# A change to a kernel

A Trainium2 kernel in raw Bass. Each change is traced through the code before it is run; then its result is given, and at the end why.

## The inputs

From the reference program:

~~~python
kernel_name = 'mk_xattn_seq_d1_seqx_r2_9019f8'
~~~

The reference program's inputs, by name, type and shape:

~~~text
x: float32 [8, 1024, 1024]
ctx_2048: float32 [8, 64, 1024]
mask_BxS2_bf1: bool [8, 64]
L0_xattn_Wq: float32 [1024, 1024]
L0_xattn_Wk: float32 [1024, 1024]
L0_xattn_Wv: float32 [1024, 1024]
L0_xattn_Wo: float32 [1024, 1024]
L0_xattn_ln_gamma: float32 [1024]
L0_xattn_ln_beta: float32 [1024]
L0_xattn_gate: float32 [1]
~~~

## The kernel

This version passes the check below. Parts that the changes do not touch are left out, as marked.

~~~python
from contextlib import ExitStack
import concourse.bass as bass
from concourse import mybir
ALU = mybir.AluOpType
ACT = mybir.ActivationFunctionType
AX = mybir.AxisListType
F32 = mybir.dt.float32
F32R = mybir.dt.float32r
U8 = mybir.dt.uint8
P = 128
EPS = 1e-5
HEAD = 64
def xattn_kernel(nc, x, x_t, ctx_x, mask, wq_t, wk_t, wv_t, wo_t, gamma, beta, gate, out):
    rows, D = x.shape
    B, S = mask.shape
    T = rows // B
    TB = 512
    NBLK = T // TB
    NC = D // P
    UNITS = NBLK * NC
    TILES = T // P
    TPB = TB // P
    CT = B * S // P
    G = NC // 2
    GROUPS = TPB * 2
    WSLOTS = 4
    SCORES_LAG, TRANSPOSE_LAG, VALUES_LAG, STORE_LAG = 1, 2, 3, 4
    assert NBLK == 2 and NC == 8 and CT == 4 and B * S == TB
    k_scr = nc.dram_tensor("k_scratch", [P, NC, B * S], F32, kind="Internal").ap()
    vhi_scr = nc.dram_tensor("v_hi_scratch", [B * S, D], F32, kind="Internal").ap()
    vlo_scr = nc.dram_tensor("v_lo_scratch", [B * S, D], F32, kind="Internal").ap()
    ot_scr = nc.dram_tensor("o_t_scratch", [B * D, T], F32, kind="Internal").ap()
    with ExitStack() as ctx:
        def sb(name, shape, dt=F32):
            return ctx.enter_context(nc.sbuf_tensor(name, shape, dt))
        def sem(name):
            return ctx.enter_context(nc.semaphore(name))
        def sems(name, n):
            return [sem(f"{name}{i}") for i in range(n)]
        banks = ctx.enter_context(nc.psum_tensor("banks", [P, 8, 512], F32))
        w_hi = sb("w_hi", [P, NC, D], F32R)
        w_lo = sb("w_lo", [P, NC, D], F32R)
        act_in = sb("act_in", [P, NC, TB])
        act_hi = sb("act_hi", [P, 2, NC, TB], F32R)
        act_lo = sb("act_lo", [P, 2, NC, TB], F32R)
        w_stage = sb("w_stage", [P, WSLOTS, D])
        k_diag = sb("k_diag", [P, NC, P])
# ... lines 48 to 60 left out
        tanh_gate = sb("tanh_gate", [P, 1])
# ... lines 62 to 77 left out
        res = [probs[:, 0:2, :], probs[:, 2:4, :], q_t[:, :, :], o_t[:, :, :]]
        consts_in = sem("consts_in")
# ... lines 80 to 83 left out
        gate_ready = sem("gate_ready")
        ctx_in = sems("ctx_in", CT)
# ... lines 86 to 97 left out
        qo_lo_made = sem("qo_lo_made")
# ... lines 99 to 107 left out
        act_loaded = sems("act_loaded", NC)
        act_hi_made = sem("act_hi_made")
        act_lo_made = sem("act_lo_made")
        q_done = sem("q_done")
        q_copied = sem("q_copied")
        scores_done = sem("scores_done")
        masked = sem("masked")
# ... lines 115 to 120 left out
        p_transposed = sem("p_transposed")
        p_hi_made = sem("p_hi_made")
        p_lo_made = sem("p_lo_made")
        o_done = sem("o_done")
        o_copied = sem("o_copied")
        o_stored = sems("o_stored", 2)
        res_in = sems("res_in", 4)
        out_done = sem("out_done")
        out_added = sem("out_added")
        out_stored = sems("out_stored", 4)
        def wait(eng, s, value):
            if not isinstance(value, int) or value > 0:
                eng.wait_ge(s, value)
        def steps(b, lags):
            for j in range(UNITS):
                for stage, lag in lags:
                    ju = j - lag
                    if ju >= 0:
                        stage(b, ju)
                    elif not isinstance(b, int) or b > 0:
                        stage(b - 1, ju + UNITS)
        def all_batches(eng, lags, between=lambda j: None):
            steps(0, lags)
            with eng.Fori(1, B - 1) as b:
                steps(b, lags)
            steps(B - 1, lags)
            for j in range(max(lag for _, lag in lags)):
                for stage, lag in lags:
                    if j < lag:
                        stage(B - 1, j - lag + UNITS)
                between(j)
        WO_CHUNKS = {0: range(0, 3), 1: range(3, 6), 2: range(6, NC)}
        def weight_chunk(w):
            c = w % NC
            return (wk_t, wv_t, wq_t, wo_t)[w // NC][c * P:(c + 1) * P, :]
        def split_target(w):
            if NC <= w < 2 * NC:
                return ring_hi[:, w % WSLOTS, :], ring_lo[:, w % WSLOTS, :]
            return w_hi[:, w % NC, :], w_lo[:, w % NC, :]
        block = ctx.enter_context(nc.Block())
        @block.sync
        def _(sp):
            def load_weight(w):
                if w - WSLOTS >= 2 * NC:
                    sp.wait_ge(qo_lo_made, w - WSLOTS - 2 * NC + 1)
                else:
                    wait(sp, kv_lo_made, w - WSLOTS + 1)
                sp.dma_start(w_stage[:, w % WSLOTS, :], weight_chunk(w)).then_inc(w_in[w % WSLOTS], 16)
            def load_act(b, blk, c, src):
                sp.dma_start(act_in[:, c, :], src[bass.ds(b * D + c * P, P), blk * TB:(blk + 1) * TB]
                             ).then_inc(act_loaded[c], 16)
            def load_k(b, q):
                for h in range(2):
# ... lines 174 to 176 left out
            def load_v(b, q):
                for h in range(2):
                    r = slice(h * HEAD, (h + 1) * HEAD)
                    for diag, scr in ((v_diag_hi, vhi_scr), (v_diag_lo, vlo_scr)):
                        src = scr[bass.ds(b * S, S), 2 * q * P:(2 * q + 2) * P].rearrange(
                            "s (g e) -> s g e", g=2)[:, :, r]
                        sp.dma_start(diag[r, 2 * q:2 * q + 2, r].bitcast(F32), src).then_inc(v_in[q], 16)
# ... lines 184 to 204 left out
            def load_second_block(chunks):
                for c in chunks:
                    sp.wait_ge(act_lo_made, c + 1)
                    load_act(0, 1, c, x_t)
            load_second_block(range(0, NC // 2))
            for i in range(2 * CT):
                sp.wait_ge(v_lo_copied, i + 1)
                r, cols = slice(i // 2 * P, (i // 2 + 1) * P), slice(i % 2 * 512, (i % 2 + 1) * 512)
                sp.dma_start(vhi_scr[r, cols], v_out_hi[i]).then_inc(v_stored[i], 16)
                sp.dma_start(vlo_scr[r, cols], v_out_lo[i]).then_inc(v_stored[i], 16)
            load_second_block(range(NC // 2, NC))
            for s in v_stored:
# ... lines 217 to 219 left out
            for w in range(24, 24 + WSLOTS):
                load_weight(w)
            def store_o(b, j):
                u = b * UNITS + j
                sp.wait_ge(o_copied, u + 1)
                sp.dma_start(ot_scr[bass.ds(b * D + j % NC * P, P), j // NC * TB:(j // NC + 1) * TB],
                             o_t[:, j % 2, :]).then_inc(o_stored[j % 2], 16)
            def load_next_kv(b, j):
                if j < NC or j % 2 == 0 or (isinstance(b, int) and b == B - 1):
                    return
                sp.wait_ge(o_done, b * UNITS + j + 1)
                load_k(b + 1, (j - NC) // 2)
                load_v(b + 1, (j - NC) // 2)
            def load_block_after_next(b, j):
                blk, c = j // NC, j % NC
                sp.wait_ge(act_lo_made, (b * NBLK + blk + 1) * NC + c + 1)
                if isinstance(b, int) and b == B - 1:
                    sp.wait_ge(o_stored[c % 2], 16 * ((blk * NC + c) // 2 + 1))
                    load_act(0, blk, c, ot_scr)
                else:
                    load_act(b + 1, blk, c, x_t)
            all_batches(sp, [(load_block_after_next, 0), (store_o, STORE_LAG), (load_next_kv, STORE_LAG)],
                        lambda j: [load_weight(w) for w in {0: (28, 29, 30), 1: (31,)}.get(j, ())])
            for s in o_stored:
                sp.wait_ge(s, 16 * B * UNITS // 2)
            def load_res(b, j):
                v = b * TILES + j
                if isinstance(b, int) and b == 0 and j < 4:
                    sp.wait_ge(p_transposed, B * UNITS)
                else:
                    sp.wait_ge(out_stored[j % 4], 16 * (b * (TILES // 4) + j // 4))
                sp.dma_start(res[j % 4], x[bass.ds(v * P, P), :].rearrange("p (a n) -> p a n", a=2)
                             ).then_inc(res_in[j % 4], 16)
            def load_out_block(b, j):
                blk = j // TPB
                if isinstance(b, int) and b == B - 1:
                    return
                for c in (2 * (j % TPB), 2 * (j % TPB) + 1):
                    sp.wait_ge(act_lo_made, ((B + b) * NBLK + blk + 1) * NC + c + 1)
                    load_act(b + 1, blk, c, ot_scr)
            def store_out(b, j):
                v = b * TILES + j
                sp.wait_ge(out_added, v + 1)
                sp.dma_start(out[bass.ds(v * P, P), :].rearrange("p (a n) -> p a n", a=2), res[j % 4]
                             ).then_inc(out_stored[j % 4], 16)
            def out_batch(b):
                last = isinstance(b, int) and b == B - 1
                for j in range(TILES):
                    if j + 2 < TILES:
                        load_res(b, j + 2)
                    elif not last:
                        load_res(b + 1, j + 2 - TILES)
                    load_out_block(b, j)
                    store_out(b, j)
            load_res(0, 0)
            load_res(0, 1)
            out_batch(0)
# ... lines 277 to 279 left out
            for s in out_stored:
                sp.wait_ge(s, 16 * B * TILES // 4)
        @block.gpsimd
        def _(pool):
            nc.gpsimd.memset(ident[:], 0.0).then_inc(ident_zero, 1)
            pool.wait_ge(ident_zero, 1)
            nc.gpsimd.affine_select(out=ident[:], in_=ident[:], compare_op=ALU.not_equal, fill=1.0, base=0,
                                    pattern=[[-1, P]], channel_multiplier=1).then_inc(ident_made, 1)
            nc.gpsimd.memset(neg_half[:], -0.5).then_inc(ident_zero, 1)
            pool.wait_ge(ident_zero, 2)
            for i in range(CT):
                pool.wait_ge(var_added, i + 1)
                nc.gpsimd.tensor_tensor(rstd[:, i:i + 1], var_eps[:, i:i + 1], neg_half[:], ALU.pow
                                        ).then_inc(rstd_made, 1)
            for w in range(2 * NC):
                if w == NC:
                    nc.gpsimd.memset(k_diag[:], 0.0).then_inc(diag_zeroed, 1)
                    nc.gpsimd.memset(v_diag_hi[:].bitcast(F32), 0.0).then_inc(diag_zeroed, 1)
                    nc.gpsimd.memset(v_diag_lo[:].bitcast(F32), 0.0).then_inc(diag_zeroed, 1)
                hi, lo = split_target(w)
                pool.wait_ge(w_hi_made, w + 1)
                nc.gpsimd.tensor_tensor(lo, w_stage[:, w % WSLOTS, :], hi.bitcast(F32), ALU.subtract
                                        ).then_inc(kv_lo_made, 1)
            def split_lo(n, par, c):
                pool.wait_ge(act_hi_made, n * NC + c + 1)
                nc.gpsimd.tensor_tensor(act_lo[:, par, c, :], act_in[:, c, :], act_hi[:, par, c, :].bitcast(F32),
                                        ALU.subtract).then_inc(act_lo_made, 1)
            for c in range(NC):
                split_lo(0, 0, c)
            def normalise(b, j):
                u = b * UNITS + j
                pr = probs[:, j % 4, :].rearrange("p (g s) -> p g s", s=S)
                rec = row_rec[:, j % 2, :].unsqueeze(2).to_broadcast([P, GROUPS, S])
                pool.wait_ge(rec_done, u + 1)
                nc.gpsimd.tensor_tensor(pr, pr, rec, ALU.mult).then_inc(probs_done, 1)
            def split_next(b, j):
                split_lo(b * NBLK + j // NC + 1, (j // NC + 1) % 2, j % NC)
            all_batches(pool, [(split_next, 0), (normalise, TRANSPOSE_LAG)])
            def out_batch(b):
                for j in range(TILES):
                    blk = j // TPB
                    if isinstance(b, int) and b == B - 1 and blk == 1:
                        continue
                    for c in (2 * (j % TPB), 2 * (j % TPB) + 1):
                        split_lo((B + b) * NBLK + blk + 1, (blk + 1) % 2, c)
            with pool.Fori(0, B - 1) as b:
                out_batch(b)
            out_batch(B - 1)
        @block.scalar
        def _(act):
            def split_weight_hi(w):
                act.wait_ge(w_in[w % WSLOTS], 16 * (w // WSLOTS + 1))
                if NC + WSLOTS <= w < 2 * NC:
                    act.wait_ge(wv_used, w - NC - WSLOTS + 1)
                elif w == 2 * NC:
                    act.wait_ge(k_done, 2)
                nc.scalar.copy(split_target(w)[0], w_stage[:, w % WSLOTS, :]).then_inc(w_hi_made, 1)
            def split_hi(n, par, c):
                nc.scalar.copy(act_hi[:, par, c, :], act_in[:, c, :]).then_inc(act_hi_made, 1)
# ... lines 339 to 359 left out
            def split_first_block(chunks):
                for c in chunks:
                    act.wait_ge(act_loaded[c], 16)
                    act.wait_ge(wv_used, 5 + c // 2)
                    split_hi(0, 0, c)
            def copy_v_hi(banks_):
                for i in banks_:
                    nc.scalar.copy(v_out_hi[i].bitcast(F32R), banks[:, i, :]).then_inc(v_hi_copied, 1)
            split_first_block(range(0, NC - 2))
            act.wait_ge(wv_used, NC)
            act.wait_ge(qo_lo_made, NC)
            copy_v_hi(range(0, 1))
            split_first_block(range(NC - 2, NC))
            copy_v_hi(range(1, 2 * CT))
            def copy_q(b, j):
                u = b * UNITS + j
                act.wait_ge(q_done, u + 1)
                wait(act, scores_done, u - 1)
                nc.scalar.copy(q_t[:, j % 2, :], banks[:, j % 2, :]).then_inc(q_copied, 1)
            def split_next(b, j):
                n = b * NBLK + j // NC
                act.wait_ge(act_loaded[j % NC], 16 * (n + 2))
                if j % NC == 0:
                    if isinstance(b, int) and b == 0 and j == 0:
                        act.wait_ge(wv_used, NC)
                    else:
                        act.wait_ge(q_done, n * NC)
                split_hi(n + 1, (j // NC + 1) % 2, j % NC)
            def exponential(b, j):
                u = b * UNITS + j
                act.wait_ge(shifted, u + 1)
                nc.scalar.activation(probs[:, j % 4, :], probs[:, j % 4, :], ACT.Exp).then_inc(exp_done, 1)
            def split_p_hi(b, j):
# ... lines 393 to 397 left out
                nc.scalar.copy(p_hi[:, j % 2, :], banks[:, 4 + j % 2, :]).then_inc(p_hi_made, 1)
            def copy_o(b, j):
                u = b * UNITS + j
                act.wait_ge(o_done, u + 1)
                wait(act, o_stored[j % 2], b * (16 * UNITS // 2) + 16 * (j // 2))
                if isinstance(b, int) and b == 0 and j < 2:
                    act.wait_ge(v_stored[4 + j], 32)
                nc.scalar.copy(o_t[:, j % 2, :], banks[:, 6 + j % 2, :]).then_inc(o_copied, 1)
            def split_wo_hi(j):
                act.wait_ge(q_done, B * UNITS)
                for c in WO_CHUNKS.get(j, ()):
                    split_weight_hi(3 * NC + c)
            all_batches(act, [(copy_q, 1), (split_p_hi, VALUES_LAG), (split_next, 0),
                              (copy_o, STORE_LAG), (exponential, SCORES_LAG)], split_wo_hi)
            def out_batch(b):
                for j in range(TILES):
                    blk = j // TPB
                    if isinstance(b, int) and b == B - 1 and blk == 1:
                        continue
                    n = (B + b) * NBLK + blk
                    for c in (2 * (j % TPB), 2 * (j % TPB) + 1):
                        act.wait_ge(act_loaded[c], 16 * (n + 2))
                        if c == 0:
                            if isinstance(b, int) and b == 0 and j == 0:
                                act.wait_ge(q_done, B * UNITS)
                            else:
                                act.wait_ge(out_done, (b * NBLK + blk) * TPB)
                        split_hi(n + 1, (blk + 1) % 2, c)
            out_batch(0)
            with act.Fori(1, B - 1) as b:
                out_batch(b)
            out_batch(B - 1)
        @block.vector
        def _(dve):
            def normalise_context(i):
                dve.wait_ge(rstd_made, i + 1)
                nc.vector.tensor_scalar(ctx_n[:, i, :], ctx_n[:, i, :], mean_var[:, i, 0:1], rstd[:, i:i + 1],
                                        ALU.subtract, ALU.mult).then_inc(normed, 1)
            for i in range(CT):
                dve.wait_ge(ctx_in[i], 16)
# ... lines 438 to 447 left out
            def split_weight_lo(w):
                hi, lo = split_target(w)
                dve.wait_ge(w_hi_made, w + 1)
                nc.vector.tensor_tensor(lo, w_stage[:, w % WSLOTS, :], hi.bitcast(F32), ALU.subtract
                                        ).then_inc(qo_lo_made, 1)
            dve.wait_ge(consts_in, 64)
            for c in range(NC):
                dve.wait_ge(a_transposed, c + 1)
                if c >= 2:
                    dve.wait_ge(a_lo_made, c - 1)
                nc.vector.tensor_scalar(q_t[:, c % 2, :], banks[:, 4 + c % 4, :], gamma_s[:, c:c + 1], beta_s[:, c:c + 1],
                                        ALU.mult, ALU.add).then_inc(a_scaled, 1)
                dve.wait_ge(a_hi_made, c + 1)
                nc.vector.tensor_tensor(a_lo[:, c, :], q_t[:, c % 2, :], a_hi[:, c, :].bitcast(F32), ALU.subtract
# ... lines 462 to 479 left out
            def grouped(j):
                return probs[:, j % 4, :].rearrange("p (g s) -> p g s", s=S)
# ... lines 482 to 504 left out
            def shift(b, j):
                u = b * UNITS + j
                dve.wait_ge(max_done, u + 1)
                top = neg_max[:, j % 2, :].unsqueeze(2).to_broadcast([P, GROUPS, S])
                nc.vector.tensor_tensor(grouped(j), grouped(j), top, ALU.add).then_inc(shifted, 1)
            all_batches(dve, [(sum_rows, TRANSPOSE_LAG), (split_p_lo, VALUES_LAG), (invert_sums, TRANSPOSE_LAG),
                              (mask_scores, SCORES_LAG), (row_max, SCORES_LAG), (shift, SCORES_LAG)],
                        lambda j: [split_weight_lo(3 * NC + c) for c in WO_CHUNKS[j]])
            def out_batch(b):
                for j in range(TILES):
                    v = b * TILES + j
                    if isinstance(b, int) and b == 0 and j == 0:
                        dve.wait_ge(gate_ready, 1)
                    dve.wait_ge(out_done, v + 1)
                    dve.wait_ge(res_in[j % 4], 16 * (b * (TILES // 4) + j // 4 + 1))
                    k = 2 * (j % 4)
                    nc.vector.scalar_tensor_tensor(out=res[j % 4], in0=banks[:, k:k + 2, :], scalar=tanh_gate[:, 0:1],
                                                   in1=res[j % 4], op0=ALU.mult, op1=ALU.add).then_inc(out_added, 1)
            out_batch(0)
            with dve.Fori(1, B - 1) as b:
                out_batch(b)
            out_batch(B - 1)
        @block.tensor
        def _(pe):
            def product(to, w_parts, m_parts, first, last):
                (wh, wl), (mh, ml) = w_parts, m_parts
                pe.matmul(to, wl, mh, start=first, stop=False)
                pe.matmul(to, wh, ml, start=False, stop=False)
                return pe.matmul(to, wh, mh, start=False, stop=last)
# ... lines 534 to 570 left out
            def q_part(b, j, chunks):
                u, blk, p = b * UNITS + j, j // NC, j % NC
                n = b * NBLK + blk
                if 0 in chunks:
                    wait(pe, q_copied, u - 1)
                    if isinstance(b, int) and b == 0 and j < 2:
                        pe.wait_ge(v_lo_copied, j + 1)
                    if isinstance(b, int) and b == 0 and j == 0:
                        pe.wait_ge(qo_lo_made, NC)
                for c in chunks:
                    if p == 0:
                        pe.wait_ge(act_lo_made, n * NC + c + 1)
                    cols = slice(p * P, (p + 1) * P)
                    m = product(banks[:, j % 2, :], (w_hi[:, c, cols], w_lo[:, c, cols]),
# ... lines 585 to 587 left out
            def q_first(b, j):
                q_part(b, j, range(0, NC // 2))
            def q_second(b, j):
                q_part(b, j, range(NC // 2, NC))
# ... lines 592 to 614 left out
            def values(b, j):
                u, p = b * UNITS + j, j % NC
                pe.wait_ge(p_lo_made, u + 1)
                wait(pe, o_copied, u - 1)
                if isinstance(b, int) and b == 0 and j < 2:
                    pe.wait_ge(v_lo_copied, 7 + j)
# ... lines 621 to 624 left out
            def out_tile(b, j, chunks):
                v, blk, t = b * TILES + j, j // TPB, j % TPB
                n = (B + b) * NBLK + blk
                if 0 in chunks:
                    if isinstance(b, int) and b == 0 and j < 4:
                        pe.wait_ge((q_copied, masked, p_lo_made, o_copied)[j], B * UNITS)
                    else:
                        pe.wait_ge(out_added, v - 3)
                for c in chunks:
                    if t == 0:
                        pe.wait_ge(act_lo_made, n * NC + c + 1)
                    if isinstance(b, int) and b == 0 and j == 0:
                        pe.wait_ge(qo_lo_made, NC + c + 1)
                    rows_ = slice(t * P, (t + 1) * P)
                    for h in range(2):
                        cols = slice(h * 512, (h + 1) * 512)
                        m = product(banks[:, 2 * (j % 4) + h, :],
                                    (act_hi[:, blk, c, rows_], act_lo[:, blk, c, rows_]),
                                    (w_hi[:, c, cols], w_lo[:, c, cols]), c == 0, c == NC - 1)
                if NC - 1 in chunks:
                    m.then_inc(out_done, 1)
            all_batches(pe, [(q_first, 0), (scores, SCORES_LAG), (q_second, 0), (values, VALUES_LAG),
                             (transpose_p, TRANSPOSE_LAG)], lambda j: out_tile(0, 0, WO_CHUNKS[j]))
            def out_batch(b):
                for j in range(TILES):
                    if not (isinstance(b, int) and b == 0 and j == 0):
                        out_tile(b, j, range(NC))
            out_batch(0)
            with pe.Fori(1, B - 1) as b:
                out_batch(b)
            out_batch(B - 1)
def kernel(x, ctx_2048, mask_BxS2_bf1, L0_xattn_Wq, L0_xattn_Wk, L0_xattn_Wv, L0_xattn_Wo,
           L0_xattn_ln_gamma, L0_xattn_ln_beta, L0_xattn_gate):
    import numpy as np
    import concourse.bacc as bacc
    from concourse.bass_utils import run_bass_kernel_spmd
    x = np.asarray(x)
    b, t, d = x.shape
    def laid(a):
        return np.ascontiguousarray(a)
    arrays = {
        "x": laid(x.reshape(b * t, d)),
        "x_t": laid(x.transpose(0, 2, 1).reshape(b * d, t)),
        "ctx_x": laid(np.asarray(ctx_2048).reshape(-1, d)),
        "mask": laid(np.asarray(mask_BxS2_bf1)),
        "wq_t": laid(np.asarray(L0_xattn_Wq).T),
        "wk_t": laid(np.asarray(L0_xattn_Wk).T),
        "wv_t": laid(np.asarray(L0_xattn_Wv).T),
        "wo_t": laid(np.asarray(L0_xattn_Wo).T),
        "gamma": laid(np.asarray(L0_xattn_ln_gamma).reshape(-1, P).T),
        "beta": laid(np.asarray(L0_xattn_ln_beta).reshape(-1, P).T),
        "gate": laid(np.asarray(L0_xattn_gate)),
    }
    nc = bacc.Bacc("TRN2", target_bir_lowering=False, num_devices=1)
    args = [nc.dram_tensor(name, a.shape, mybir.dt.from_np(a.dtype), kind="ExternalInput").ap()
            for name, a in arrays.items()]
    out = nc.dram_tensor("out", (b * t, d), F32, kind="ExternalOutput").ap()
    xattn_kernel(nc, *args, out)
    r = run_bass_kernel_spmd(nc, [arrays], core_ids=[0])
    return r.results[0]["out"].reshape(b, t, d)
~~~

## The check

Each version is built for the chip and then run in the instruction-level simulator with its race detector on. The run must end, and the outputs must be finite and agree with the reference within bounds. A version can fail by a data race, a semaphore race, a deadlock, NaN or inf, wrong values, a read of memory that it has not written, or a refusal by the build. The simulator fills memory that was never written with NaN and refuses most reads of bytes that still belong to an earlier tile.

## Change 1, to the kernel above

~~~diff
--- before.py
+++ after.py
@@ -76,12 +76,15 @@
         v_out_lo = [probs[:, i, :] for i in range(4)] + [o_t[:, i, :] for i in range(2)] + \
                    [p_hi[:, i, :].bitcast(F32) for i in range(2)]
         res = [probs[:, 0:2, :], probs[:, 2:4, :], q_t[:, :, :], o_t[:, :, :]]
+        wo_sum = sb("wo_sum", [P, 2, TB])
+        neg_tanh_gate = sb("neg_tanh_gate", [P, 1])
         consts_in = sem("consts_in")
         ident_zero = sem("ident_zero")
         ident_made = sem("ident_made")
         diag_zeroed = sem("diag_zeroed")
         mask_step = sem("mask_step")
         gate_ready = sem("gate_ready")
+        gate_negated = sem("gate_negated")
         ctx_in = sems("ctx_in", CT)
         stats_made = sem("stats_made")
         mean_made = sem("mean_made")
@@ -95,7 +98,7 @@
         w_in = sems("w_in", WSLOTS)
         w_hi_made = sem("w_hi_made")
         kv_lo_made = sem("kv_lo_made")
-        qo_lo_made = sem("qo_lo_made")
+        wq_lo_made = sem("wq_lo_made")
         k_done = sem("k_done")
         wv_used = sem("wv_used")
         k_copied = sem("k_copied")
@@ -124,45 +127,100 @@
         o_done = sem("o_done")
         o_copied = sem("o_copied")
         o_stored = sems("o_stored", 2)
+        wo_in = sems("wo_in", NC)
+        wo_hi_made = sem("wo_hi_made")
+        wo_early_lo = sem("wo_early_lo")
+        wo_summed = sem("wo_summed")
+        wo_lo_made = sem("wo_lo_made")
+        o_block_in = sems("o_block_in", 2)
+        part_summed = sem("part_summed")
+        part_hi_made = sem("part_hi_made")
+        part_lo_made = sem("part_lo_made")
+        product_done = sem("product_done")
+        consumed = sem("consumed")
         res_in = sems("res_in", 4)
-        out_done = sem("out_done")
-        out_added = sem("out_added")
         out_stored = sems("out_stored", 4)
         def wait(eng, s, value):
             if not isinstance(value, int) or value > 0:
                 eng.wait_ge(s, value)
-        def steps(b, lags):
-            for j in range(UNITS):
+        def steps(b, lags, count):
+            for j in range(count):
                 for stage, lag in lags:
                     ju = j - lag
                     if ju >= 0:
                         stage(b, ju)
                     elif not isinstance(b, int) or b > 0:
-                        stage(b - 1, ju + UNITS)
-        def all_batches(eng, lags, between=lambda j: None):
-            steps(0, lags)
+                        stage(b - 1, ju + count)
+        def all_batches(eng, lags, between=lambda j: None, count=UNITS):
+            steps(0, lags, count)
             with eng.Fori(1, B - 1) as b:
-                steps(b, lags)
-            steps(B - 1, lags)
+                steps(b, lags, count)
+            steps(B - 1, lags, count)
             for j in range(max(lag for _, lag in lags)):
                 for stage, lag in lags:
                     if j < lag:
-                        stage(B - 1, j - lag + UNITS)
+                        stage(B - 1, j - lag + count)
                 between(j)
-        WO_CHUNKS = {0: range(0, 3), 1: range(3, 6), 2: range(6, NC)}
         def weight_chunk(w):
             c = w % NC
-            return (wk_t, wv_t, wq_t, wo_t)[w // NC][c * P:(c + 1) * P, :]
+            return (wk_t, wv_t, wq_t)[w // NC][c * P:(c + 1) * P, :]
         def split_target(w):
             if NC <= w < 2 * NC:
                 return ring_hi[:, w % WSLOTS, :], ring_lo[:, w % WSLOTS, :]
             return w_hi[:, w % NC, :], w_lo[:, w % NC, :]
+        PRODUCTS = {
+            1: (((0, 0), +1, (1, 1)), ((0, 0), +1, (1, 1)), (((0, 0), +1), ((1, 1), +1))),
+            2: (((1, 0), +1, (1, 1)), ((0, 0), 0, None), (((1, 0), +1), ((1, 1), -1))),
+            3: (((0, 0), 0, None), ((0, 1), -1, (1, 1)), (((0, 1), +1), ((1, 1), +1))),
+            4: (((1, 1), 0, None), ((1, 0), -1, (0, 0)), (((0, 0), +1), ((1, 0), +1))),
+            5: (((0, 0), +1, (0, 1)), ((1, 1), 0, None), (((0, 0), -1), ((0, 1), +1))),
+            6: (((1, 0), -1, (0, 0)), ((0, 0), +1, (0, 1)), (((1, 1), +1),)),
+            7: (((0, 1), -1, (1, 1)), ((1, 0), +1, (1, 1)), (((0, 0), +1),)),
+        }
+        ORDER = (2, 5, 3, 7, 4, 6, 1)
+        HC = NC // 2
+        PAIRS = T // (2 * P)
+        ITEMS = len(ORDER) * PAIRS
+        RING, PBANKS = 4, 7
+        CONSUME_LAG = 4
+        EARLY = 2 * HC
+        def items(b):
+            first = isinstance(b, int) and b == 0
+            tiles = [[0, 1], [2], [3]] if first else [[0], [1], [2], [3]]
+            return [(m, g) for group in tiles for m in ORDER for g in group]
+        def sums_before(b, k):
+            return sum(PRODUCTS[m][0][1] != 0 for m, _ in items(b)[:k])
+        SUMS = sums_before(0, ITEMS)
+        stage_pieces = w_stage[:].rearrange("p s (h t) -> p (s h) t", h=2)
+        o_block = [act_in[:], stage_pieces]
+        o_sum = k_diag[:].rearrange("p (s c) t -> p s c t", s=2)
+        def o_part(g, rc):
+            (r, c), tok = rc, (g % 2) * 2 * P
+            return o_block[g // 2][:, c * HC:(c + 1) * HC, tok + r * P:tok + (r + 1) * P]
+        def ring(k):
+            s = HC + k % RING
+            return (act_hi[:, 1, s, :].rearrange("p (c t) -> p c t", c=HC),
+                    act_lo[:, 1, s, :].rearrange("p (c t) -> p c t", c=HC))
+        def wo_parts(m):
+            if m in (2, 5):
+                r = slice(0, HC) if m == 2 else slice(HC, NC)
+                return act_hi[:, 0, r, :], act_lo[:, 0, r, :]
+            if m == 1:
+                return act_hi[:, 1, 0:HC, :], act_lo[:, 1, 0:HC, :]
+            q = 2 * (3, 7, 4, 6).index(m)
+            return (w_hi[:, q:q + 2, :].rearrange("p a (b n) -> p (a b) n", b=2),
+                    w_lo[:, q:q + 2, :].rearrange("p a (b n) -> p (a b) n", b=2))
+        WO_SUMS = {3: ((0, 2), (1, 1)), 7: ((0, 3), (1, 1)), 4: ((0, 3), (1, 2)), 6: ((1, 2), (0, 4)),
+                   1: ((0, 5), (1, 3))}
+        WO_LOADS = [(0, 1, (0, 0), None), (1, 1, (1, 1), None), (0, 2, (0, 1), None), (0, 3, (1, 0), 3),
+                    (1, 2, (0, 0), 7), (0, 4, (0, 1), 4), (1, 3, (1, 1), 6), (0, 5, (0, 0), 6)]
+        SUMMED = ORDER[2:]
         block = ctx.enter_context(nc.Block())
         @block.sync
         def _(sp):
             def load_weight(w):
                 if w - WSLOTS >= 2 * NC:
-                    sp.wait_ge(qo_lo_made, w - WSLOTS - 2 * NC + 1)
+                    sp.wait_ge(wq_lo_made, w - WSLOTS - 2 * NC + 1)
                 else:
                     wait(sp, kv_lo_made, w - WSLOTS + 1)
                 sp.dma_start(w_stage[:, w % WSLOTS, :], weight_chunk(w)).then_inc(w_in[w % WSLOTS], 16)
@@ -217,8 +275,18 @@
                 sp.wait_ge(s, 32)
             for q in range(G):
                 load_v(0, q)
-            for w in range(24, 24 + WSLOTS):
-                load_weight(w)
+            def load_wo(half, gen, rc, after):
+                r, c = rc
+                for i in range(HC):
+                    if after:
+                        sp.wait_ge(wo_summed, SUMMED.index(after) * HC + i + 1)
+                    elif gen == 2:
+                        sp.wait_ge(wo_early_lo, i + 1)
+                    sp.dma_start(stage_pieces[:, half * HC + i, :],
+                                 wo_t[(r * HC + i) * P:(r * HC + i + 1) * P, c * 512:(c + 1) * 512]
+                                 ).then_inc(wo_in[half * HC + i], 16)
+            load_wo(*WO_LOADS[0])
+            load_wo(*WO_LOADS[1])
             def store_o(b, j):
                 u = b * UNITS + j
                 sp.wait_ge(o_copied, u + 1)
@@ -232,6 +300,8 @@
                 load_v(b + 1, (j - NC) // 2)
             def load_block_after_next(b, j):
                 blk, c = j // NC, j % NC
+                if isinstance(b, int) and b == B - 1 and blk == 1:
+                    return
                 sp.wait_ge(act_lo_made, (b * NBLK + blk + 1) * NC + c + 1)
                 if isinstance(b, int) and b == B - 1:
                     sp.wait_ge(o_stored[c % 2], 16 * ((blk * NC + c) // 2 + 1))
@@ -239,46 +309,55 @@
                 else:
                     load_act(b + 1, blk, c, x_t)
             all_batches(sp, [(load_block_after_next, 0), (store_o, STORE_LAG), (load_next_kv, STORE_LAG)],
-                        lambda j: [load_weight(w) for w in {0: (28, 29, 30), 1: (31,)}.get(j, ())])
+                        lambda j: load_wo(*WO_LOADS[2]) if j == 0 else None)
             for s in o_stored:
                 sp.wait_ge(s, 16 * B * UNITS // 2)
-            def load_res(b, j):
-                v = b * TILES + j
-                if isinstance(b, int) and b == 0 and j < 4:
-                    sp.wait_ge(p_transposed, B * UNITS)
+            sp.wait_ge(p_transposed, B * UNITS)
+            def tile_rows(ap, b, g, r):
+                return ap[bass.ds((b * 2 * PAIRS + 2 * g + r) * P, P), :].rearrange("p (a n) -> p a n", a=2)
+            def load_res(b, g):
+                for r in range(2):
+                    t = 2 * (g % 2) + r
+                    src = tile_rows(x, b, g, r)
+                    wait(sp, out_stored[t], 16 * (2 * b + g // 2))
+                    sp.dma_start(res[t], src).then_inc(res_in[t], 16)
+            def store_out(b, g):
+                first = isinstance(b, int) and b == 0 and g < 2
+                to = [tile_rows(out, b, g, r) for r in range(2)]
+                sp.wait_ge(consumed, 2 * len(ORDER) if first else b * ITEMS + (g + 1) * len(ORDER))
+                for r in range(2):
+                    t = 2 * (g % 2) + r
+                    sp.dma_start(to[r], res[t]).then_inc(out_stored[t], 16)
+            def o_rows(b, blk):
+                return ot_scr[bass.ds(b * D, D), blk * TB:(blk + 1) * TB].rearrange("(c p) t -> p c t", p=P)
+            def out_batch(b):
+                src = o_rows(b, 1)
+                if isinstance(b, int) and b == 0:
+                    sp.wait_ge(wo_summed, len(SUMMED) * HC)
                 else:
-                    sp.wait_ge(out_stored[j % 4], 16 * (b * (TILES // 4) + j // 4))
-                sp.dma_start(res[j % 4], x[bass.ds(v * P, P), :].rearrange("p (a n) -> p a n", a=2)
-                             ).then_inc(res_in[j % 4], 16)
-            def load_out_block(b, j):
-                blk = j // TPB
-                if isinstance(b, int) and b == B - 1:
-                    return
-                for c in (2 * (j % TPB), 2 * (j % TPB) + 1):
-                    sp.wait_ge(act_lo_made, ((B + b) * NBLK + blk + 1) * NC + c + 1)
-                    load_act(b + 1, blk, c, ot_scr)
-            def store_out(b, j):
-                v = b * TILES + j
-                sp.wait_ge(out_added, v + 1)
-                sp.dma_start(out[bass.ds(v * P, P), :].rearrange("p (a n) -> p a n", a=2), res[j % 4]
-                             ).then_inc(out_stored[j % 4], 16)
-            def out_batch(b):
-                last = isinstance(b, int) and b == B - 1
-                for j in range(TILES):
-                    if j + 2 < TILES:
-                        load_res(b, j + 2)
-                    elif not last:
-                        load_res(b + 1, j + 2 - TILES)
-                    load_out_block(b, j)
-                    store_out(b, j)
+                    sp.wait_ge(part_lo_made, b * ITEMS)
+                sp.dma_start(o_block[1], src).then_inc(o_block_in[1], 16)
+                for g in range(2):
+                    store_out(b, g)
+                    load_res(b, g + 2)
+                if not (isinstance(b, int) and b == B - 1):
+                    src = o_rows(b + 1, 0)
+                    sp.wait_ge(part_lo_made, b * ITEMS + ITEMS // 2)
+                    sp.dma_start(o_block[0], src).then_inc(o_block_in[0], 16)
+                for g in range(2, PAIRS):
+                    store_out(b, g)
+                    if not (isinstance(b, int) and b == B - 1):
+                        load_res(b + 1, g - 2)
             load_res(0, 0)
             load_res(0, 1)
+            for load in WO_LOADS[3:]:
+                load_wo(*load)
             out_batch(0)
             with sp.Fori(1, B - 1) as b:
                 out_batch(b)
             out_batch(B - 1)
             for s in out_stored:
-                sp.wait_ge(s, 16 * B * TILES // 4)
+                sp.wait_ge(s, 16 * B * PAIRS // 2)
         @block.gpsimd
         def _(pool):
             nc.gpsimd.memset(ident[:], 0.0).then_inc(ident_zero, 1)
@@ -313,18 +392,51 @@
                 pool.wait_ge(rec_done, u + 1)
                 nc.gpsimd.tensor_tensor(pr, pr, rec, ALU.mult).then_inc(probs_done, 1)
             def split_next(b, j):
+                if isinstance(b, int) and b == B - 1 and j >= NC:
+                    k = j - NC
+                    hi, lo = wo_parts(ORDER[k // HC])
+                    pool.wait_ge(wo_hi_made, k + 1)
+                    nc.gpsimd.tensor_tensor(lo[:, k % HC, :], stage_pieces[:, k, :], hi[:, k % HC, :].bitcast(F32),
+                                            ALU.subtract).then_inc(wo_early_lo, 1)
+                    return
                 split_lo(b * NBLK + j // NC + 1, (j // NC + 1) % 2, j % NC)
-            all_batches(pool, [(split_next, 0), (normalise, TRANSPOSE_LAG)])
-            def out_batch(b):
-                for j in range(TILES):
-                    blk = j // TPB
-                    if isinstance(b, int) and b == B - 1 and blk == 1:
-                        continue
-                    for c in (2 * (j % TPB), 2 * (j % TPB) + 1):
-                        split_lo((B + b) * NBLK + blk + 1, (blk + 1) % 2, c)
-            with pool.Fori(0, B - 1) as b:
-                out_batch(b)
-            out_batch(B - 1)
+            def sum_o(b, k):
+                m, g = items(b)[k]
+                (one, sign, other), _, _ = PRODUCTS[m]
+                if sign == 0:
+                    return
+                n = sums_before(b, k)
+                if n >= 2 or not isinstance(b, int) or b > 0:
+                    bb, nn = (b, n - 2) if n >= 2 else (b - 1, n - 2 + SUMS)
+                    kk = max(i for i in range(ITEMS) if sums_before(bb, i) == nn
+                             and PRODUCTS[items(bb)[i][0]][0][1] != 0)
+                    pool.wait_ge(part_lo_made, bb * ITEMS + kk + 1)
+                if isinstance(b, int) and b == 0 and g < 2:
+                    if k == 0:
+                        for c in range(NC):
+                            pool.wait_ge(act_loaded[c], 16 * (B * NBLK + 1))
+                        pool.wait_ge(scores_done, B * UNITS)
+                elif k % len(ORDER) == 0:
+                    pool.wait_ge(o_block_in[g // 2], 16 * (b + (1 if g // 2 else 0)))
+                nc.gpsimd.tensor_tensor(o_sum[:, n % 2], o_part(g, one), o_part(g, other),
+                                        ALU.add if sign > 0 else ALU.subtract).then_inc(part_summed, 1)
+            def sum_wo(b, k):
+                if not (isinstance(b, int) and b == 0 and k % 2 == 0 and k // 2 < len(SUMMED)):
+                    return
+                m = SUMMED[k // 2]
+                (h1, gen1), (h2, gen2) = WO_SUMS[m]
+                for c in range(HC):
+                    n = k // 2 * HC + c
+                    pool.wait_ge(wo_in[h1 * HC + c], 16 * gen1)
+                    pool.wait_ge(wo_in[h2 * HC + c], 16 * gen2)
+                    wait(pool, wo_lo_made, n - 1)
+                    nc.gpsimd.tensor_tensor(wo_sum[:, n % 2, :], stage_pieces[:, h1 * HC + c, :],
+                                            stage_pieces[:, h2 * HC + c, :],
+                                            ALU.add if PRODUCTS[m][1][1] > 0 else ALU.subtract
+                                            ).then_inc(wo_summed, 1)
+            all_batches(pool, [(split_next, 0), (normalise, TRANSPOSE_LAG)], lambda j: sum_o(0, j))
+            all_batches(pool, [(lambda b, k: None if isinstance(b, int) and b == 0 and k < 2 else sum_o(b, k), 0),
+                               (sum_wo, 0)], count=ITEMS)
         @block.scalar
         def _(act):
             def split_weight_hi(w):
@@ -367,7 +479,7 @@
                     nc.scalar.copy(v_out_hi[i].bitcast(F32R), banks[:, i, :]).then_inc(v_hi_copied, 1)
             split_first_block(range(0, NC - 2))
             act.wait_ge(wv_used, NC)
-            act.wait_ge(qo_lo_made, NC)
+            act.wait_ge(wq_lo_made, NC)
             copy_v_hi(range(0, 1))
             split_first_block(range(NC - 2, NC))
             copy_v_hi(range(1, 2 * CT))
@@ -378,6 +490,14 @@
                 nc.scalar.copy(q_t[:, j % 2, :], banks[:, j % 2, :]).then_inc(q_copied, 1)
             def split_next(b, j):
                 n = b * NBLK + j // NC
+                if isinstance(b, int) and b == B - 1 and j >= NC:
+                    k = j - NC
+                    act.wait_ge(wo_in[k], 16)
+                    if k == 0:
+                        act.wait_ge(q_done, n * NC)
+                    nc.scalar.copy(wo_parts(ORDER[k // HC])[0][:, k % HC, :], stage_pieces[:, k, :]
+                                   ).then_inc(wo_hi_made, 1)
+                    return
                 act.wait_ge(act_loaded[j % NC], 16 * (n + 2))
                 if j % NC == 0:
                     if isinstance(b, int) and b == 0 and j == 0:
@@ -403,30 +523,33 @@
                 if isinstance(b, int) and b == 0 and j < 2:
                     act.wait_ge(v_stored[4 + j], 32)
                 nc.scalar.copy(o_t[:, j % 2, :], banks[:, 6 + j % 2, :]).then_inc(o_copied, 1)
-            def split_wo_hi(j):
-                act.wait_ge(q_done, B * UNITS)
-                for c in WO_CHUNKS.get(j, ()):
-                    split_weight_hi(3 * NC + c)
+            def split_o_hi(b, k):
+                m, g = items(b)[k]
+                (one, sign, _), _, _ = PRODUCTS[m]
+                if isinstance(b, int) and b == 0 and k < RING:
+                    act.wait_ge(q_done, B * UNITS)
+                else:
+                    act.wait_ge(product_done, b * ITEMS + k - RING + 1)
+                n = sums_before(b, k)
+                if sign:
+                    act.wait_ge(part_summed, b * SUMS + n + 1)
+                    src = o_sum[:, n % 2]
+                else:
+                    act.wait_ge(part_summed, b * SUMS + n)
+                    src = o_part(g, one)
+                nc.scalar.copy(ring(k)[0], src).then_inc(part_hi_made, 1)
+            def split_wo_hi(b, k):
+                if not (isinstance(b, int) and b == 0 and k % 2 == 0 and k // 2 < len(SUMMED)):
+                    return
+                for c in range(HC):
+                    n = k // 2 * HC + c
+                    act.wait_ge(wo_summed, n + 1)
+                    nc.scalar.copy(wo_parts(SUMMED[k // 2])[0][:, c, :], wo_sum[:, n % 2, :]).then_inc(wo_hi_made, 1)
             all_batches(act, [(copy_q, 1), (split_p_hi, VALUES_LAG), (split_next, 0),
-                              (copy_o, STORE_LAG), (exponential, SCORES_LAG)], split_wo_hi)
-            def out_batch(b):
-                for j in range(TILES):
-                    blk = j // TPB
-                    if isinstance(b, int) and b == B - 1 and blk == 1:
-                        continue
-                    n = (B + b) * NBLK + blk
-                    for c in (2 * (j % TPB), 2 * (j % TPB) + 1):
-                        act.wait_ge(act_loaded[c], 16 * (n + 2))
-                        if c == 0:
-                            if isinstance(b, int) and b == 0 and j == 0:
-                                act.wait_ge(q_done, B * UNITS)
-                            else:
-                                act.wait_ge(out_done, (b * NBLK + blk) * TPB)
-                        split_hi(n + 1, (blk + 1) % 2, c)
-            out_batch(0)
-            with act.Fori(1, B - 1) as b:
-                out_batch(b)
-            out_batch(B - 1)
+                              (copy_o, STORE_LAG), (exponential, SCORES_LAG)],
+                        lambda j: split_o_hi(0, j) if j < 3 else None)
+            all_batches(act, [(lambda b, k: None if isinstance(b, int) and b == 0 and k < 3 else split_o_hi(b, k), 0),
+                              (split_wo_hi, 0)], count=ITEMS)
         @block.vector
         def _(dve):
             def normalise_context(i):
@@ -449,7 +572,7 @@
                 hi, lo = split_target(w)
                 dve.wait_ge(w_hi_made, w + 1)
                 nc.vector.tensor_tensor(lo, w_stage[:, w % WSLOTS, :], hi.bitcast(F32), ALU.subtract
-                                        ).then_inc(qo_lo_made, 1)
+                                        ).then_inc(wq_lo_made, 1)
             dve.wait_ge(consts_in, 64)
             for c in range(NC):
                 dve.wait_ge(a_transposed, c + 1)
@@ -507,23 +630,44 @@
                 dve.wait_ge(max_done, u + 1)
                 top = neg_max[:, j % 2, :].unsqueeze(2).to_broadcast([P, GROUPS, S])
                 nc.vector.tensor_tensor(grouped(j), grouped(j), top, ALU.add).then_inc(shifted, 1)
+            def split_o_lo(b, k):
+                m, g = items(b)[k]
+                (one, sign, _), _, _ = PRODUCTS[m]
+                hi, lo = ring(k)
+                dve.wait_ge(part_hi_made, b * ITEMS + k + 1)
+                src = o_sum[:, sums_before(b, k) % 2] if sign else o_part(g, one)
+                nc.vector.tensor_tensor(lo, src, hi.bitcast(F32), ALU.subtract).then_inc(part_lo_made, 1)
             all_batches(dve, [(sum_rows, TRANSPOSE_LAG), (split_p_lo, VALUES_LAG), (invert_sums, TRANSPOSE_LAG),
                               (mask_scores, SCORES_LAG), (row_max, SCORES_LAG), (shift, SCORES_LAG)],
-                        lambda j: [split_weight_lo(3 * NC + c) for c in WO_CHUNKS[j]])
-            def out_batch(b):
-                for j in range(TILES):
-                    v = b * TILES + j
-                    if isinstance(b, int) and b == 0 and j == 0:
-                        dve.wait_ge(gate_ready, 1)
-                    dve.wait_ge(out_done, v + 1)
-                    dve.wait_ge(res_in[j % 4], 16 * (b * (TILES // 4) + j // 4 + 1))
-                    k = 2 * (j % 4)
-                    nc.vector.scalar_tensor_tensor(out=res[j % 4], in0=banks[:, k:k + 2, :], scalar=tanh_gate[:, 0:1],
-                                                   in1=res[j % 4], op0=ALU.mult, op1=ALU.add).then_inc(out_added, 1)
-            out_batch(0)
-            with dve.Fori(1, B - 1) as b:
-                out_batch(b)
-            out_batch(B - 1)
+                        lambda j: split_o_lo(0, j))
+            dve.wait_ge(gate_ready, 1)
+            nc.vector.tensor_scalar(neg_tanh_gate[:], tanh_gate[:], -1.0, None, ALU.mult).then_inc(gate_negated, 1)
+            dve.wait_ge(gate_negated, 1)
+            def split_wo_lo(b, k):
+                if not (isinstance(b, int) and b == 0 and k % 2 == 0 and k // 2 < len(SUMMED)):
+                    return
+                hi, lo = wo_parts(SUMMED[k // 2])
+                for c in range(HC):
+                    n = k // 2 * HC + c
+                    dve.wait_ge(wo_hi_made, EARLY + n + 1)
+                    nc.vector.tensor_tensor(lo[:, c, :], wo_sum[:, n % 2, :], hi[:, c, :].bitcast(F32), ALU.subtract
+                                            ).then_inc(wo_lo_made, 1)
+            def consume(b, k):
+                m, g = items(b)[k]
+                dve.wait_ge(product_done, b * ITEMS + k + 1)
+                wait(dve, consumed, b * ITEMS + k)
+                if m == ORDER[0]:
+                    for r in range(2):
+                        dve.wait_ge(res_in[2 * (g % 2) + r], 16 * (2 * b + g // 2 + 1))
+                uses = PRODUCTS[m][2]
+                for (r, c), sign in uses:
+                    to = res[2 * (g % 2) + r][:, c, :]
+                    by = tanh_gate if sign > 0 else neg_tanh_gate
+                    last = nc.vector.scalar_tensor_tensor(out=to, in0=banks[:, k % PBANKS, :], scalar=by[:, 0:1],
+                                                          in1=to, op0=ALU.mult, op1=ALU.add)
+                last.then_inc(consumed, 1)
+            all_batches(dve, [(lambda b, k: None if isinstance(b, int) and b == 0 and k < 3 else split_o_lo(b, k), 0),
+                              (split_wo_lo, 0), (consume, CONSUME_LAG)], count=ITEMS)
         @block.tensor
         def _(pe):
             def product(to, w_parts, m_parts, first, last):
@@ -576,7 +720,7 @@
                     if isinstance(b, int) and b == 0 and j < 2:
                         pe.wait_ge(v_lo_copied, j + 1)
                     if isinstance(b, int) and b == 0 and j == 0:
-                        pe.wait_ge(qo_lo_made, NC)
+                        pe.wait_ge(wq_lo_made, NC)
                 for c in chunks:
                     if p == 0:
                         pe.wait_ge(act_lo_made, n * NC + c + 1)
@@ -622,37 +766,29 @@
                     pe.wait_ge(v_in[p // 2], 64 * b + 64)
                 product(banks[:, 6 + j % 2, :], (v_diag_hi[:, p, :], v_diag_lo[:, p, :]),
                         (p_hi[:, j % 2, :], p_lo[:, j % 2, :]), True, True).then_inc(o_done, 1)
-            def out_tile(b, j, chunks):
-                v, blk, t = b * TILES + j, j // TPB, j % TPB
-                n = (B + b) * NBLK + blk
-                if 0 in chunks:
-                    if isinstance(b, int) and b == 0 and j < 4:
-                        pe.wait_ge((q_copied, masked, p_lo_made, o_copied)[j], B * UNITS)
-                    else:
-                        pe.wait_ge(out_added, v - 3)
-                for c in chunks:
-                    if t == 0:
-                        pe.wait_ge(act_lo_made, n * NC + c + 1)
-                    if isinstance(b, int) and b == 0 and j == 0:
-                        pe.wait_ge(qo_lo_made, NC + c + 1)
-                    rows_ = slice(t * P, (t + 1) * P)
-                    for h in range(2):
-                        cols = slice(h * 512, (h + 1) * 512)
-                        m = product(banks[:, 2 * (j % 4) + h, :],
-                                    (act_hi[:, blk, c, rows_], act_lo[:, blk, c, rows_]),
-                                    (w_hi[:, c, cols], w_lo[:, c, cols]), c == 0, c == NC - 1)
-                if NC - 1 in chunks:
-                    m.then_inc(out_done, 1)
+            def out_product(b, k):
+                m, g = items(b)[k]
+                first = isinstance(b, int) and b == 0
+                if first and k < PBANKS:
+                    pe.wait_ge((q_copied, q_copied, masked, masked, p_lo_made, p_lo_made, o_copied)[k], B * UNITS)
+                else:
+                    pe.wait_ge(consumed, b * ITEMS + k - PBANKS + 1)
+                pe.wait_ge(part_lo_made, b * ITEMS + k + 1)
+                o_hi, o_lo = ring(k)
+                w_hi_, w_lo_ = wo_parts(m)
+                for c in range(HC):
+                    if first and g == 0:
+                        if m in SUMMED:
+                            pe.wait_ge(wo_lo_made, SUMMED.index(m) * HC + c + 1)
+                        else:
+                            pe.wait_ge(wo_early_lo, ORDER.index(m) * HC + c + 1)
+                    last = product(banks[:, k % PBANKS, :], (o_hi[:, c, :], o_lo[:, c, :]),
+                                   (w_hi_[:, c, :], w_lo_[:, c, :]), c == 0, c == HC - 1)
+                last.then_inc(product_done, 1)
             all_batches(pe, [(q_first, 0), (scores, SCORES_LAG), (q_second, 0), (values, VALUES_LAG),
-                             (transpose_p, TRANSPOSE_LAG)], lambda j: out_tile(0, 0, WO_CHUNKS[j]))
-            def out_batch(b):
-                for j in range(TILES):
-                    if not (isinstance(b, int) and b == 0 and j == 0):
-                        out_tile(b, j, range(NC))
-            out_batch(0)
-            with pe.Fori(1, B - 1) as b:
-                out_batch(b)
-            out_batch(B - 1)
+                             (transpose_p, TRANSPOSE_LAG)], lambda j: out_product(0, j))
+            all_batches(pe, [(lambda b, k: None if isinstance(b, int) and b == 0 and k < 3 else out_product(b, k), 0)],
+                        count=ITEMS)
 def kernel(x, ctx_2048, mask_BxS2_bf1, L0_xattn_Wq, L0_xattn_Wk, L0_xattn_Wv, L0_xattn_Wo,
            L0_xattn_ln_gamma, L0_xattn_ln_beta, L0_xattn_gate):
     import numpy as np
~~~

### Trace

1. The diff, hunk by hunk.
 - New SBUF: `wo_sum` [P,2,512] and `neg_tanh_gate` [P,1]. New semaphores: `gate_negated`, `wo_in`, `wo_hi_made`, `wo_early_lo`, `wo_summed`, `wo_lo_made`, `o_block_in`, `part_*`, `product_done`, `consumed`. `qo_lo_made` becomes `wq_lo_made`; `out_done` and `out_added` go.
 - `steps`/`all_batches` gain `count`. Tables `PRODUCTS`, `ORDER`, `WO_SUMS` and `WO_LOADS` describe a seven-product scheme.
 - Views: `stage_pieces` over `w_stage`, `o_block` over `act_in` and `w_stage`, `o_sum` over `k_diag`, ring and Wo parts over `act_hi`/`act_lo`/`w_hi`/`w_lo`.
 - sync: Wo and o-block loads, residual loads and stores by pairs of tiles.
 - gpsimd: early Wo lo parts, `sum_o`, `sum_wo`. scalar: early Wo hi, `split_o_hi`, `split_wo_hi`. vector: `split_o_lo`, `split_wo_lo`, `consume`. tensor: `out_product` over banks 0 to 6.

2. Is the algebra right? In `PRODUCTS`, product 1 is (A00+A11)(B00+B11), 2 is (A10+A11)B00, 3 is A00(B01-B11), 4 is A11(B10-B00), 5 is (A00+A01)B11, 6 is (A10-A00)(B00+B01), 7 is (A01-A11)(B10+B11). The uses give C00=1+4-5+7, C01=3+5, C10=2+4, C11=1-2+3+6, which is the Strassen identity. `WO_SUMS` against `WO_LOADS`: 3 takes half 0 generation 2 (B01) and half 1 generation 1 (B11); 7 and 4 share generation 3 of half 0 (B10); 6 and 1 also match. The values are as intended.

3. Do the first Wo loads overwrite live Wq data? `load_wo(*WO_LOADS[0])` has no wait of its own, since `after` is None and `gen` is 1. The sync queue has earlier passed `sp.wait_ge(v_lo_copied, i + 1)` up to 8. Scalar starts `copy_v_hi` only after `act.wait_ge(wq_lo_made, NC)`. The v lo code between them is left out, but it subtracts the hi part. The removed `load_weight(24..)` waits thus look covered through that chain.

4. Reuse of `act_hi[:, 0]` by early pieces: scalar at (B-1, j=8) waits `q_done, n * NC` with n=2B-1, so every q of the even block is done. Gpsimd follows on `wo_hi_made, k + 1`. Ordered.

5. Batch sizes: T=1024, so PAIRS=4, ITEMS=28, and five of the seven products need an o sum, so SUMS=20. 28 divides by 7 and by 4, so bank and ring indices agree across batches. In batch 0, `items(0)` begins (2,0), (2,1), (5,0), (5,1), (3,0), (3,1). Later batches differ in their first 14 items only, so lagged stages with b-1 see the same last items.

6. The tails of the first `all_batches` on each engine decide which early items run there. `between(j)` runs for `range(max(lag ...))`:
 - gpsimd: lags 0 and `TRANSPOSE_LAG`=2, so j=0,1, giving `sum_o(0,0)` and `sum_o(0,1)`.
 - scalar: max lag 4 with `if j < 3`, giving `split_o_hi(0,0..2)`.
 - vector: max lag `VALUES_LAG`=3, giving `split_o_lo(0,0..2)`.
 - tensor: max lag 3, giving `out_product(0,0..2)`.
 The second loops skip k<2 on gpsimd and k<3 on the others, so each item runs once. The open question is whether item 2, whose sum lies in gpsimd's second loop, arrives in time for the three tails that need it.

7. Items 0 and 1. `sum_o(0,0)` waits `act_loaded[c], 16 * (B * NBLK + 1)`; each chunk is loaded 2B times from x and once from `ot_scr`, which meets it. It also waits `scores_done, B * UNITS`, met by the tail scores. Scalar then sees `part_summed` 1, vector `part_hi_made` 1. Item 1 is the same with 2. These pass.

8. Item 2 is (m=5, g=0). `PRODUCTS[5][0]` is `((0, 0), +1, (0, 1))`, so sign is 1, and `sums_before(0, 2)` is 2. Scalar runs `act.wait_ge(part_summed, b * SUMS + n + 1)`, that is 3. Only the third `sum_o` on gpsimd brings `part_summed` to 3, at k=2 of its second `all_batches`.

9. What does gpsimd do before that? The second loop's stages per k are `sum_o` (None for k<2), then `sum_wo`. At k=0, `sum_wo(0, 0)` runs: k%2==0, m=`SUMMED[0]`=3, four pieces.
 - c=0: n=0, `wait(pool, wo_lo_made, n - 1)` has value -1, no wait.
 - c=1: n=1, value 0, no wait.
 - c=2: n=2, value 1, a real wait for `wo_lo_made` to reach 1.
 - c=3 would wait for 2.
 Gpsimd therefore stands at c=2 of k=0, ahead of `sum_o(0,2)`, until `wo_lo_made` is 1.

10. Who increments `wo_lo_made`? Only `split_wo_lo` on vector, in its second `all_batches` at k=0. Before that, vector issues its first loop's tail, whose `between(2)` is `split_o_lo(0, 2)` with `dve.wait_ge(part_hi_made, b * ITEMS + k + 1)`, value 3. `part_hi_made` 3 comes from scalar's `split_o_hi(0, 2)`, held in step 8. Moreover `split_wo_lo` needs `wo_hi_made` at `EARLY + n + 1`=9, and scalar makes that in `split_wo_hi`, also behind `split_o_hi(0, 2)`.

11. The cycle: gpsimd waits for `wo_lo_made` 1 (vector); vector waits for `part_hi_made` 3 (scalar); scalar waits for `part_summed` 3 (gpsimd, behind its own wait). Could one engine run past its wait? The queues of Scalar, Vector and GpSimd are strict FIFO by the Trainium skill's PSUM page, so no later instruction overtakes. Could B alter it? All three places are batch 0 items in straight code, and none depends on B. The left-out bodies cannot increment the three new semaphores, since every new name enters in a diff line.

12. Remaining places. `o_block[0]` is reloaded after `part_lo_made` at b*28+14, when both groups of that block are read. `o_block[1]` waits `wo_summed` 20 in batch 0. `out_product` takes a bank after `consumed` k-6, so item k-7 is consumed. `wo_sum` adds 4096 bytes per partition; the total cannot be formed from the printed lines. `scalar_tensor_tensor` reads one PSUM input, which is legal. None of these is met before the stop.

13. Weighing: the cycle of step 11 arises on every schedule as the attention phase drains, before product 2 and before any output store. A deadlock is the forecast; no earlier race or wrong value was found.

Verdict before the run: it deadlocks (chance of passing: 3 in 100).

### Result

The version deadlocked.

~~~text
DeadlockException: Deadlock detected!
simulate(): machine quiescent with 9 timeline(s) still parked — deadlock:
  Core 0: DVE waits for ACT, ACT waits for PL, PL waits for DVE.
  The program has branches, so an instruction said to be still to come may never run.
  Core 0: DVE is stuck at I-3791 (TensorTensor, kernel.py:639): part_hi_made (Sem194) is 2 and must be >= 3. ACT I-2537 (TensorCopy, kernel.py:540) would add 1, but ACT is stuck at it; 81 more instructions would add to it.
  Core 0: ACT is stuck at I-2537 (TensorCopy, kernel.py:540): part_summed (Sem193) is 2 and must be >= 3. PL I-1446 (TensorTensor, kernel.py:421) would add 1, but comes 3 instructions after I-1440, where PL is stuck; 57 more instructions would add to it.
  Core 0: PL is stuck at I-1440 (TensorTensor, kernel.py:433): wo_lo_made (Sem190) is 0 and must be >= 1. DVE I-3796 (TensorTensor, kernel.py:653) would add 1, but comes 3 instructions after I-3791, where DVE is stuck; 19 more instructions would add to it.
  Core 0: PE is stuck at I-7106 (EventSemaphore, just before kernel.py:675): part_lo_made (Sem195) is 2 and must be >= 3. DVE I-3791 (TensorTensor, kernel.py:639) would add 1, but DVE is stuck at it; 81 more instructions would add to it.
  Core 0: SP is stuck at I-796 (DMACopy, kernel.py:293): o_copied (Sem176) is 127 and must be >= 128. ACT I-2540
~~~

## Trying a fix

Steps 8 to 11 found this ring: DVE at `part_hi_made` 2 of 3, ACT at `part_summed` 2 of 3, PL at `wo_lo_made` 0 of 1. The message is cut after SP's line. A repair must put `sum_o(0, 2)` ahead of `sum_wo(0, 0)`, matching the other engines' tails.

~~~diff
--- before.py
+++ after.py
@@ -435,6 +435,7 @@
                                             ALU.add if PRODUCTS[m][1][1] > 0 else ALU.subtract
                                             ).then_inc(wo_summed, 1)
-            all_batches(pool, [(split_next, 0), (normalise, TRANSPOSE_LAG)], lambda j: sum_o(0, j))
-            all_batches(pool, [(lambda b, k: None if isinstance(b, int) and b == 0 and k < 2 else sum_o(b, k), 0),
+            all_batches(pool, [(split_next, 0), (normalise, TRANSPOSE_LAG)],
+                        lambda j: [sum_o(0, k) for k in ((0,), (1, 2))[j]])
+            all_batches(pool, [(lambda b, k: None if isinstance(b, int) and b == 0 and k < 3 else sum_o(b, k), 0),
                                (sum_wo, 0)], count=ITEMS)
         @block.scalar
~~~

Item 2's sum needs only `part_lo_made` 1, which vector's tail supplies at j=0, and it now follows the last `normalise`. Each sum still runs once, so `part_summed` keeps its counts. From k=3 on, every Wo sum needs only earlier steps of the other engines. The main risk is a fault hidden so far: the first of the two writes in `consume` carries no increment, and `consume` has never run. The order of waits looks sound. Chance of passing: 77 in 100.

The patched version passed the check.

The run confirms that `sum_o(0, 2)` ahead of `sum_wo(0, 0)` cures the deadlock; the patched version was not run on a chip. It adds one small order: gpsimd's first Wo sum now follows that sum. "A repair must" is too strong: two-item tails on scalar, vector and tensor would also break the ring. "only earlier steps" is false: a step's last two Wo sums wait for lo parts of that same step. The message breaks off inside SP's line, not after it.

## Why change 1 failed

The rule is that in-order engines must not wait in a ring: each engine's program order and the three waits, all in the code, decide the case. Before the change, gpsimd's output phase waited only for scalar's `act_hi_made`, so it had no wait of its own on vector there. The Trainium skill's PSUM page gives these queues as strict FIFO, so a chip would hang too (not run).

The trace in hindsight. Steps 8 to 11 decided it, and the result bears out their three waits; the printed message does not mention `wo_hi_made`.

Step 10 places the increments of `wo_lo_made` in "`split_wo_lo` on vector, in its second `all_batches` at k=0"; the first increment is there, but `split_wo_lo` also runs at k=2, 4, 6 and 8, 20 increments in all.

Step 3 rested in part on left-out lines (the v lo code); the passing run raised no objection to those loads. In step 12, "None of these is met before the stop" is too wide: the failing version was built and run, so `wo_sum` fits in SBUF. The patched version ran the other places through and passed the check.

Step 13 puts the stop "before product 2"; it comes before item 2, which is product 5. Tensor waits for `part_lo_made` 3, so it had already passed items 0 and 1, which are product 2.

To carry over. When work is moved into the drain of lagged per-engine loops, count how many items each engine issues there. Then check that the producer of the last one has no wait ahead of it that depends on its consumers.
